# A change to a kernel

A Trainium2 kernel in raw Bass. Each change is traced through the code before it is run; then its result is given, and at the end why.

## The inputs

From the reference program:

~~~python
kernel_name = 'mk_seq_postln_d1_jaxref_r8_fb465f'
_drawn_inputs = setup_inputs
def setup_inputs(seed: int=0):
    np.random.seed(seed)
    _w = jnp.asarray
    def _L0_attn_setup():
        import jax, jax.numpy as jnp
        import numpy as np
        HEADS = 16
        DIM_HEAD = 64
        HEIGHT = 16
        KERNEL = 5
        DILATION = 1
        ALPHA = 32 ** 2
        def stable_softmax(t, axis=-1, alpha=ALPHA):
            t = t / alpha
            t = t - jax.lax.stop_gradient(jnp.max(t, axis=axis, keepdims=True))
            return jax.nn.softmax(t * alpha, axis=axis)
        key = jax.random.key(seed)
        ks = jax.random.split(key, 5)
        b, n, dim = (4, 4097, 128)
        inner = HEADS * DIM_HEAD
        x = jax.random.normal(ks[0], (b, n, dim), dtype=jnp.float32)
        w_qkv = jax.random.normal(ks[1], (dim, 3 * inner), dtype=jnp.float32) * dim ** (-0.5)
        w_out = jax.random.normal(ks[2], (inner, dim), dtype=jnp.float32) * inner ** (-0.5)
        b_out = jax.random.normal(ks[3], (dim,), dtype=jnp.float32) * 0.02
        w_th = jax.random.normal(ks[4], (HEADS, HEADS), dtype=jnp.float32) * HEADS ** (-0.5)
        return {'x': x, 'w_qkv': w_qkv, 'w_out': w_out, 'b_out': b_out, 'w_th': w_th}
    _L0_attn_in = _L0_attn_setup()
    def _L0_ffn_setup():
        import jax, jax.numpy as jnp
        import numpy as np
        EPS = 1e-08
        def _ternary_linear(x, w):
            alpha = jnp.mean(jnp.abs(w))
            w_t = jnp.sign(w) * (jnp.abs(w) > 0.5 * alpha).astype(w.dtype)
            w_q = w + jax.lax.stop_gradient(w_t - w)
            d = x.shape[-1]
            rms = jnp.sqrt(jnp.sum(x * x, axis=-1, keepdims=True)) / jnp.sqrt(jnp.asarray(d, x.dtype))
            x_norm = x / (rms + EPS)
            return jnp.einsum('bsd,fd->bsf', x_norm, w_q)
        key = jax.random.key(seed)
        k1, k2, k3 = jax.random.split(key, 3)
        d_model, d_ff = (128, 512)
        B, S = (4, 512)
        x = jax.random.normal(k1, (B, S, d_model), dtype=jnp.float32)
        w_up = jax.random.normal(k2, (d_ff, d_model), dtype=jnp.float32) * 0.02
        w_down = jax.random.normal(k3, (d_model, d_ff), dtype=jnp.float32) * 0.02
        return {'x': x, 'w_up': w_up, 'w_down': w_down}
    _L0_ffn_in = _L0_ffn_setup()
    _d = {'L0_attn_x': _L0_attn_in['x'], 'L0_attn_w_qkv': _L0_attn_in['w_qkv'], 'L0_attn_w_out': _L0_attn_in['w_out'], 'L0_attn_b_out': _L0_attn_in['b_out'], 'L0_attn_w_th': _L0_attn_in['w_th'], 'L0_ffn_w_up': _L0_ffn_in['w_up'], 'L0_ffn_w_down': _L0_ffn_in['w_down']}
    _x0 = _d['L0_attn_x']
    _d['L0_attn_x'] = jax.random.normal(jax.random.fold_in(jax.random.key(seed), 1), (2, 1024, 128), dtype=_x0.dtype)
    del _x0
    return _d
def setup_inputs(seed=0):
    import zlib
    import numpy as np
    out = dict(_drawn_inputs(seed))
    spreads = {}
    factors = {'L0_attn_b_out': 2.782}
    for name, (base, spread) in spreads.items():
        noise = np.random.default_rng([zlib.crc32(name.encode()), seed]).standard_normal(out[name].shape)
        drawn = base * np.exp(spread * noise) if base else spread * noise
        out[name] = jnp.asarray(drawn.astype(out[name].dtype))
    for name, factor in factors.items():
        out[name] = (out[name] * factor).astype(out[name].dtype)
    return out
~~~

## The kernel

This version passes the check below. Parts that the changes do not touch are left out, as marked.

~~~python
import concourse.bass as bass
from concourse import mybir
from contextlib import ExitStack
F32 = mybir.dt.float32
F32R = mybir.dt.float32r
BF16 = mybir.dt.bfloat16
ALU = mybir.AluOpType
ACT = mybir.ActivationFunctionType
AX = mybir.AxisListType
RADD = bass.bass_isa.ReduceOp.add
B, N, D = 2, 1024, 128
H, DH = 16, 64
INNER = H * DH
FF = 512
P = 128
BLK = 16
SEG = BLK + 1
WIN = 3 * SEG - 1
PITCH = 64
IL = 8
# ... lines 21 to 23 left out
CHUNK = 256
CBLK = CHUNK // BLK
CPAIR = CBLK // 2
STEP_BLK = 4
SLOTS = IBLK // STEP_BLK
TILES = 2 * STEP_BLK
NEG = -float(2.0 ** 100)
LEAD = 2 * BLK
SCALE = float(DH) ** -0.5
EPS_LN, EPS_RMS = 1e-5, 1e-8
TPI = ITER_TOK // P
CT = CHUNK // P
# ... lines 36 to 43 stand in the diff
    ctx = ExitStack()
    with ctx:
        def sb(name, shape, dt=F32):
            return ctx.enter_context(nc.sbuf_tensor(name, shape, dt))
        def sem(name):
            return ctx.enter_context(nc.semaphore(name))
# ... lines 50 to 69 left out
        wdT = sb("wdT", [P, FT, P], F32R)
# ... lines 71 to 81 left out
        gT, gTh, gTl = [sb("gT", [P, FT, CHUNK])], [sb("gTh", [P, FT, CHUNK], F32R)], [sb("gTl", [P, FT, CHUNK], F32R)]
        dS = sb("dS", [P, CHUNK])
        y2 = [sb(f"y2_{i}", [P, CT, P]) for i in range(2)]
        st = sb("st", [P, CT, 6])
        mv = [sb(f"mv{i}", [P, CT, 2]) for i in range(2)]
        st2 = sb("st2", [P, CT, 6])
        mv2 = [sb(f"mv2_{i}", [P, CT, 2]) for i in range(2)]
        var_in = [sb(f"var_in{i}", [P, 2, CT]) for i in range(2)]
        roots = [sb(f"roots{i}", [P, 2, CT]) for i in range(2)]
# ... lines 91 to 96 stand in the diff
            wT = pb("wT", [P, 24, P])
            w_sb = [pb(f"w_sb{i}", [P, INNER]) for i in range(2)]
            PT = pb("PT", [P, H, P])
            wo_p = pb("wo_p", [P, 8, IL, H])
            w_sb.append(pb("w_sb2", [P, INNER]))
            wo_sb = pb("wo_sb", [P, 8, P])
            R = pb("R", [P, H, P])
# ... lines 104 to 106 left out
        with ExitStack() as last:
            gT.append(last.enter_context(nc.sbuf_tensor("gT6", [P, FT, CHUNK], F32)))
            gTh.append(last.enter_context(nc.sbuf_tensor("gTh6", [P, FT, CHUNK], F32R)))
            gTl.append(last.enter_context(nc.sbuf_tensor("gTl6", [P, FT, CHUNK], F32R)))
            gsq = last.enter_context(nc.sbuf_tensor("gsq", [P, FT, CHUNK], F32))
            res.append(last.enter_context(nc.sbuf_tensor("res7", [P, CT, P], F32)))
            y2.append(last.enter_context(nc.sbuf_tensor("y2_7", [P, CT, P], F32)))
        with ExitStack() as attention:
            def ab(name, shape, dt=F32):
                return attention.enter_context(nc.sbuf_tensor(name, shape, dt))
# ... lines 117 to 126 left out
        bank = [ctx.enter_context(nc.psum_tensor(f"bank{i}", [P, 512], F32)) for i in range(8)]
        S_BANK, F_BANK, Y_BANK, T_BANK, C_BANK, O_BANK = 0, [1, 3], [2, 3], 4, [5, 6], 7
        s_xq = [sem(f"s_xq{i}") for i in range(2 * B)]
        s_wqkv = [sem(f"s_wqkv{c}") for c in range(3)]
        s_wout, s_small, s_wff = map(sem, ("s_wout", "s_small", "s_wff"))
        s_ident, s_pool, s_const, s_sel8, s_kron, s_zero = map(sem, (
            "s_ident", "s_pool", "s_const", "s_sel8", "s_kron", "s_zero"))
        s_fill, s_eva, s_evd = map(sem, ("s_fill", "s_evac_act", "s_evac_dve"))
        s_wop, s_x0T, s_raw0, s_pt, s_R = map(sem, ("s_wop", "s_x0T", "s_raw0", "s_pt", "s_R"))
        s_asum, s_thr, s_ternd, s_tern = map(sem, ("s_asum", "s_thr", "s_ternd", "s_tern"))
        s_mask, s_sel = sem("s_mask"), sem("s_sel")
        MASKS = 1 + 4 + 2
        s_raw, s_xwh, s_xwl, s_ones = map(sem, ("s_raw", "s_xw_high", "s_xw_low", "s_ones"))
        s_Y, s_Ye = sem("s_Y"), sem("s_Ye")
        s_S, s_max, s_sub, s_exp, s_sum, s_rec, s_norm = map(sem, (
            "s_S", "s_max", "s_sub", "s_exp", "s_sum", "s_rec", "s_norm"))
        s_T, s_ATh, s_ATl = map(sem, ("s_T", "s_ATh", "s_ATl"))
        s_C, s_CTh, s_CTl = map(sem, ("s_C", "s_CTh", "s_CTl"))
        s_O = sem("s_O")
        s_xr = sem("s_xr")
        f_stage, f_aT, f_res, f_st, f_var, f_vin, f_roots, f_rms, f_inv, f_rn, f_x1n, f_x1 = map(sem, (
            "f_stage", "f_aT", "f_res", "f_st", "f_var", "f_vin", "f_roots", "f_rms", "f_inv", "f_rn", "f_x1n", "f_x1"))
        f_xT, f_xTh, f_xTl, f_up, f_gelu, f_gh, f_gl, f_sq, f_sum = map(sem, (
            "f_xT", "f_xTh", "f_xTl", "f_up", "f_gelu", "f_gh", "f_gl", "f_sq", "f_sum"))
# ... lines 151 to 157 stand in the diff
                 + [("w", i, (2, 3, 4, 5)[i], "ADAD"[i]) for i in range(4)]
                 + [("g", i, (6, 7, 0, 1)[i], "AD") for i in range(4)])
        BETWEEN = [[("x", 1, 4, "AD"), ("w", 4, 5, "A")],
                   [("w", 5, 6, "D")],
                   [("p", 0, 7, "A"), ("p", 1, 1, "D")],
# ... lines 163 to 171 stand in the diff
            return next(n for n, f in enumerate(ALLF) if f[:2] == (kind, i)) + 1
        def read_no(who, kind, i):
            return sum(who in f[3] for f in ALLF[:fill_no(kind, i)])
        def bank_free(eng, kind, i):
            n = fill_no(kind, i) - 1
            for before in reversed(ALLF[:n]):
                if before[2] == ALLF[n][2]:
                    if "A" in before[3]:
                        eng.wait_ge(s_eva, read_no("A", *before[:2]))
                    if "D" in before[3]:
                        eng.wait_ge(s_evd, read_no("D", *before[:2]))
                    return
        def need(eng, semaphore, count):
            if count > 0:
                eng.wait_ge(semaphore, count)
# ... lines 187 to 198 left out
        def rows_done(n):
            return 16 * sum(row_parts(m) for m in range(n + 1))
        def own(n):
            return 2 if n == CHUNKS - 1 else n % 2
# ... lines 203 to 213 stand in the diff
        def up_bank(n, t):
            return bank[UP_BANK.get(n, F_BANK)[t]]
        def at_bank(n):
            return bank[AT_BANK.get(n, F_BANK[1])]
        def dn_bank(n):
            return bank[DN_BANK.get(n, F_BANK[0])]
        def ss_bank(n):
            return bank[O_BANK] if n >= 5 else dn_bank(n)
# ... lines 222 to 238 left out
        def _(sp):
# ... lines 240 to 254 left out
            def window(I, par):
                b = I // 2
                for q in range(2):
                    for a in range(3):
                        s0 = 1 + (I % 2) * ITER_TOK + par * CHUNK + BLK * (q + a - 2)
                        own = slice(64 * q + SEG * a, 64 * q + SEG * a + BLK)
                        if s0 < 1:
                            sp.dma_start(raw[own, 0, :], zrow[0:BLK, :]).then_inc(s_raw, 16)
                            first, last = 1, CPAIR
                        elif s0 + CHUNK > N:
# ... lines 265 to 269 left out
                            first, last = 0, CPAIR - 1
                        else:
                            first, last = 0, CPAIR
# ... lines 273 to 287 left out
            def residual_rows(n):
# ... lines 289 to 292 left out
                else:
                    sp.dma_start(xr[:, 0, :], x[b, t0:t0 + P, :]).then_inc(s_xr, 16)
                    sp.dma_start(xr[0:P - 1, 1, :], x[b, t0 + P:N, :]).then_inc(s_xr, 16)
                    sp.dma_start(xr[P - 1:P, 1, :], x[b, 0:1, :]).then_inc(s_xr, 16)
            def store(n):
                sp.wait_ge(f_out, CT * (n + 1))
                r0 = n // 4 * N
                t0 = r0 + 1 + n % 4 * CHUNK
                if n % 4 < 3:
                    sp.dma_start(flat[t0:t0 + CHUNK, :].rearrange("(m p) c -> p m c", p=P), y2[own(n)][:, :, :]).then_inc(f_store[own(n)], 16)
                else:
                    sp.dma_start(flat[t0:t0 + P, :], y2[own(n)][:, 0, :]).then_inc(f_store[own(n)], 16)
                    sp.dma_start(flat[t0 + P:r0 + N, :], y2[own(n)][0:P - 1, 1, :]).then_inc(f_store[own(n)], 16)
                    sp.dma_start(flat[r0:r0 + 1, :], y2[own(n)][P - 1:P, 1, :]).then_inc(f_store[own(n)], 16)
            def next_window(c):
                sp.wait_ge(s_xwl, c)
                window(*divmod(c, 2))
            residual_rows(0)
            for c in range(1, CHUNKS):
# ... lines 312 to 315 left out
                    residual_rows(c - 2)
            store(CHUNKS - 5)
            residual_rows(CHUNKS - 2)
            residual_rows(CHUNKS - 1)
# ... lines 320 to 328 stand in the diff
        @block.gpsimd
        def _(pool):
            nc.gpsimd.memset(ident[:, :], 0.0).then_inc(s_pool, 1)
            pool.wait_ge(s_pool, 1)
# ... lines 333 to 342 left out
            for r in range(2):
                for f in range(2):
                    own = m[0:IL, r, f, :, 2 * SEG:WIN]
                    nc.gpsimd.affine_select(out=own, in_=own, compare_op=ALU.is_ge, fill=NEG, base=IL * f,
# ... lines 347 to 357 left out
            def rows_high(c):
                pool.wait_ge(s_raw, landed(c))
                need(pool, s_C, 8 * (c - 1))
                nc.gpsimd.tensor_copy(xw[c % 2][used, :, 0, :], raw[used, :, :]).then_inc(s_xwh, 1)
            def rows_low(c):
                pool.wait_ge(s_xwh, c + 1)
                nc.gpsimd.tensor_tensor(xw[c % 2][used, :, 1, :], raw[used, :, :], f32(xw[c % 2][used, :, 0, :]),
                                        ALU.subtract).then_inc(s_xwl, 1)
# ... lines 366 to 378 left out
            def hidden_low(n, t):
                pool.wait_ge(f_gh, 2 * n + t + 1)
                need(pool, f_dn, n)
                o = slice(2 * t, 2 * t + 2)
                tt(gTl[n == 6][:, o, :], gT[n == 6][:, o, :], f32(gTh[n == 6][:, o, :]), ALU.subtract).then_inc(f_gl, 1)
            def hidden_root(n):
                pool.wait_ge(f_hss, n + 1)
                tt(hroot[:, :], hss[:, :], exps[:, 1, :], ALU.pow).then_inc(f_hroot, 1)
            def last_root(n):
                pool.wait_ge(f_var2, n + 1)
                need(pool, f_out, CT * (n - 1))
                tt(rstd2[n % 2][:, :], var2[:, :], exps[:, 0, :], ALU.pow).then_inc(f_rstd2, 1)
            for s in range(STEPS):
                for n, k in ffn(s):
                    if k == 4:
                        hidden_low(n, 0)
                        hidden_low(n, 1)
                    if k == 5:
                        hidden_root(n)
                normalise(s)
                for n, k in ffn(s):
                    if k == 0:
# ... lines 401 to 412 stand in the diff
            last_root(5)
            hidden_root(6)
            hidden_root(7)
            last_root(6)
            last_root(7)
        @block.scalar
        def _(act):
# ... lines 420 to 426 left out
            def fills(fs):
                for kind, i, bk, who in fs:
                    if "A" not in who:
                        continue
                    act.wait_ge(s_fill, fill_no(kind, i))
                    if kind == "x":
                        copy(xTh[:, 512 * (i % 3):512 * (i % 3) + 512], bank[bk][:, :]).then_inc(s_eva, 1)
                    elif kind == "w":
                        copy(wT[:, 4 * i:4 * i + 4, :], bank[bk][:, :].rearrange("p (t c) -> p t c", t=4)).then_inc(s_eva, 1)
                    elif kind == "g":
                        hs = heads(i)
                        copy(Gh[:, hs[0]:hs[-1] + 1:2, :], bank[bk][:, :].rearrange("p (t c) -> p t c", t=4),
                             scale=SCALE).then_inc(s_eva, 1)
                    elif kind == "p":
                        hs = heads(i)
                        copy(PT[:, hs[0]:hs[-1] + 1:2, :], bank[bk][:, :].rearrange("p (t c) -> p t c", t=4)).then_inc(s_eva, 1)
                    elif kind == "m":
                        o = Mh[:, :, 32 * i:32 * i + 32].rearrange("p h (a b) -> p a h b", b=IL)
                        copy(o, bank[bk][:, :].rearrange("p (a h b) -> p a h b", a=4, b=IL)).then_inc(s_eva, 1)
                    elif kind == "t":
                        copy(wuT[:, :], bank[bk][:, :]).then_inc(s_eva, 1)
# ... lines 448 to 453 left out
            def ct_hi(s):
                if s % 4 == 0:
                    need(act, s_O, s // 4 - 1)
                for q in range(2):
                    act.wait_ge(s_C, 2 * s + 1 + q)
                    copy(ct_view(CTh[s // 4 % 2], s % 4, q), c_view(s, q)).then_inc(s_CTh, 1)
# ... lines 460 to 470 left out
            def stage(n):
                act.wait_ge(s_O, n + 1)
                need(act, f_aT, n)
                add_bias = lambda o, i: nc.scalar.activation(o, i, ACT.Identity, bias=b_sb[:, 0:1])
                if n % 4 < 3:
                    add_bias(attnS[:, :], bank[O_BANK][:, 0:CHUNK]).then_inc(f_stage, 1)
                else:
                    add_bias(attnS[:, 0:CHUNK - 1], bank[O_BANK][:, 0:CHUNK - 1])
                    add_bias(attnS[:, CHUNK - 1:CHUNK], bosT[:, n // 4:n // 4 + 1]).then_inc(f_stage, 1)
            def x1_hi(n):
                act.wait_ge(f_xT, n + 1)
                need(act, f_up, 2 * n)
                copy(x1Th[:, :], at_bank(n)[:, 0:CHUNK]).then_inc(f_xTh, 1)
            def gelu(n, t):
                act.wait_ge(f_up, 2 * n + t + 1)
                need(act, f_ss, {6: 0, 7: 6}.get(n, n))
                nc.scalar.activation(gT[n == 6][:, 2 * t:2 * t + 2, :], up_bank(n, t)[:, :].rearrange("p (f c) -> p f c", f=2),
                                     ACT.Gelu).then_inc(f_gelu, 1)
            def hidden_high(n, t):
                act.wait_ge(f_gelu, 2 * n + t + 1)
                need(act, f_dn, n if n < 6 else 0)
                o = slice(2 * t, 2 * t + 2)
                copy(gTh[n == 6][:, o, :], gT[n == 6][:, o, :]).then_inc(f_gh, 1)
            def squares(n, t):
                act.wait_ge(f_gelu, 2 * n + t + 1)
# ... lines 496 to 498 left out
                else:
                    act.wait_ge(f_ss, n)
                nc.scalar.activation(squared(n)[:, o, :], gT[n == 6][:, o, :], ACT.Square).then_inc(f_sum, 1)
            def down_out(n):
# ... lines 503 to 513 stand in the diff
                    ct_hi(s - LAG - 1)
                if s >= LAG:
                    at_hi(s - LAG)
                y_out(s, 0)
# ... lines 518 to 520 left out
                for n, k in ffn(s):
                    if k == 4:
                        squares(n, 0)
                        squares(n, 1)
                y_out(s, 1)
# ... lines 526 to 571 stand in the diff
        def _(dve):
            v = nc.vector
            dve.wait_ge(s_ident, 1)
            v.tensor_reduce(sel8[:, :], ident[:, :].rearrange("p (g k) -> p k g", k=IL), AX.X, ALU.add).then_inc(s_sel8, 1)
            def fills(fs):
                for kind, i, bk, who in fs:
                    if "D" not in who:
                        continue
                    dve.wait_ge(s_fill, fill_no(kind, i))
                    if kind == "x":
                        dve.wait_ge(s_eva, read_no("A", kind, i))
# ... lines 583 to 590 left out
                        v.tensor_tensor(xTl[:, o], bank[bk][:, :], f32(xTh[:, o]), ALU.subtract).then_inc(s_evd, 1)
# ... lines 592 to 635 left out
            def ternary():
# ... lines 637 to 639 left out
                for k in range(2):
                    v.scalar_tensor_tensor(out=w_ff[:, k, :], in0=w_ff[:, k, :], scalar=tsum[:, 4 + k:5 + k],
                                           in1=tern[:, k, :], op0=ALU.is_gt, op1=ALU.subtract).then_inc(s_tern, 1)
            def ct_lo(s):
                for q in range(2):
                    dve.wait_ge(s_CTh, 2 * s + 1 + q)
                    v.tensor_tensor(ct_view(CTl[s // 4 % 2], s % 4, q), c_view(s, q),
                                    ct_view(f32(CTh[s // 4 % 2][:, :, :]), s % 4, q), ALU.subtract).then_inc(s_CTl, 1)
            def at_lo(s):
                dve.wait_ge(s_ATh, s + 1)
                v.tensor_tensor(AT[:, 1, :], bank[T_BANK][:, :], f32(AT[:, 0, :]),
                                ALU.subtract).then_inc(s_ATl, 1)
            def shift(s):
# ... lines 653 to 657 left out
                v.tensor_tensor(E[k][:, :, 0:WIN], scores, mx[k][:, :].unsqueeze(2).broadcast_to([P, TILES, WIN]),
                                ALU.subtract).then_inc(s_sub, 1)
# ... lines 660 to 662 left out
                v.tensor_reduce(sm[k][:, :], E[k][:, :, 0:WIN], AX.X, ALU.add).then_inc(s_sum, 1)
                dve.wait_ge(s_sum, s + 1)
                v.reciprocal(rc[k][:, :], sm[k][:, :]).then_inc(s_rec, 1)
# ... lines 666 to 671 stand in the diff
                for i in range(CT):
                    v.bn_stats(st[:, i, :], res[own(n)][:, i, :]).then_inc(f_st, 1)
                dve.wait_ge(f_st, CT * (n + 1))
# ... lines 675 to 677 left out
                need(dve, f_roots, n - 1)
                v.tensor_scalar(var_in[n % 2][:, 0, :], mv[n % 2][:, :, 1], EPS_LN, None, ALU.add).then_inc(f_vin, 1)
                v.tensor_copy(var_in[n % 2][:, 1, :], mv[n % 2][:, :, 1]).then_inc(f_vin, 1)
            def up_input(n):
                dve.wait_ge(f_roots, n + 1)
                for i in range(CT):
                    v.scalar_tensor_tensor(out=rms[:, i:i + 1], in0=roots[n % 2][:, 1, i:i + 1], scalar=roots[n % 2][:, 0, i:i + 1],
                                           in1=eps_rms[:, i:i + 1], op0=ALU.mult, op1=ALU.add).then_inc(f_rms, 1)
                dve.wait_ge(f_rms, CT * (n + 1))
                v.reciprocal(inv[:, :], rms[:, :]).then_inc(f_inv, 1)
                dve.wait_ge(f_inv, n + 1)
                v.tensor_tensor(rn[:, :], inv[:, :], roots[n % 2][:, 0, :], ALU.mult).then_inc(f_rn, 1)
                dve.wait_ge(f_rn, n + 1)
                for i in range(CT):
                    v.tensor_scalar(x1n[:, i, :], res[own(n)][:, i, :], mv[n % 2][:, i, 0:1], rn[:, i:i + 1], ALU.subtract,
                                    ALU.mult).then_inc(f_x1n, 1)
            def layernorm(n):
                for i in range(CT):
                    v.tensor_scalar(res[own(n)][:, i, :], res[own(n)][:, i, :], mv[n % 2][:, i, 0:1], roots[n % 2][:, 0, i:i + 1], ALU.subtract,
                                    ALU.mult).then_inc(f_x1, 1)
# ... lines 698 to 700 left out
            def hidden_high(n, t):
                dve.wait_ge(f_gelu, 2 * n + t + 1)
                need(dve, f_dn, n)
                o = slice(2 * t, 2 * t + 2)
                v.tensor_copy(gTh[n == 6][:, o, :], gT[n == 6][:, o, :]).then_inc(f_gh, 1)
            def hidden_low(n, t):
                dve.wait_ge(f_gh, 2 * n + t + 1)
                need(dve, f_dn, n)
                o = slice(2 * t, 2 * t + 2)
                v.tensor_tensor(gTl[n == 6][:, o, :], gT[n == 6][:, o, :], f32(gTh[n == 6][:, o, :]), ALU.subtract).then_inc(f_gl, 1)
            def hidden_sum(n):
                dve.wait_ge(f_ss, n + 1)
                need(dve, f_hroot, n)
                v.tensor_scalar(hss[:, :], ss_bank(n)[:, CHUNK:CHUNK + CT], 1.0 / FF, None, ALU.mult).then_inc(f_hss, 1)
            def second_sum(n):
                dve.wait_ge(f_hroot, n + 1)
                dve.wait_ge(f_back, n + 1)
                v.tensor_scalar(hden[:, :], hroot[:, :], EPS_RMS, None, ALU.add).then_inc(f_hden, 1)
                dve.wait_ge(f_hden, n + 1)
                v.reciprocal(hinv[:, :], hden[:, :]).then_inc(f_hinv, 1)
                dve.wait_ge(f_hinv, n + 1)
                dve.wait_ge(f_x1, CT * (n + 1))
                need(dve, f_store[own(n)], stored(n) - 16 * row_parts(n))
                for i in range(CT):
                    v.scalar_tensor_tensor(out=y2[own(n)][:, i:i + 1, :], in0=dn_bank(n)[:, P * i:P * i + P].unsqueeze(1),
                                           scalar=hinv[:, i:i + 1], in1=res[own(n)][:, i:i + 1, :],
                                           op0=ALU.mult, op1=ALU.add).then_inc(f_y2, 1)
            def second_norm(n):
                for i in range(CT):
                    dve.wait_ge(f_y2, CT * n + 1 + i)
                    v.bn_stats(st2[:, i, :], y2[own(n)][:, i, :]).then_inc(f_st2, 1)
                dve.wait_ge(f_st2, CT * (n + 1))
                for i in range(CT):
                    v.bn_aggr(mv2[n % 2][:, i, :], st2[:, i, :]).then_inc(f_agg2, 1)
# ... lines 735 to 750 stand in the diff
                    dve.wait_ge(s_pt, 16)
                if s > LAG:
                    ct_lo(s - LAG - 1)
                if s >= LAG:
                    at_lo(s - LAG)
                for n, k in ffn(s):
                    if k == 5:
                        hidden_sum(n)
                    if k == 1:
                        up_input(n)
                shift(s)
                for n, k in ffn(s):
                    if k == 5:
                        second_sum(n)
                    if k == 2:
                        layernorm(n)
# ... lines 767 to 773 stand in the diff
                        residual(n)
                    if k == 6:
# ... lines 776 to 816 stand in the diff
            mm = nc.tensor.matmul
            def split3(o, wh, wl, rh, rl, start=True, stop=True, **k):
                mm(o, wh, rh, start=start, stop=False, **k)
                mm(o, wh, rl, start=False, stop=False, **k)
                return mm(o, wl, rh, start=False, stop=stop, **k)
            def y_part(bk, chunk_cols, h0):
                for n in range(2):
                    ins = split3(bank[bk][:, CHUNK * n:CHUNK * (n + 1)], Gh[:, h0 + n, :], Gl[:, h0 + n, :],
                                 xTh[:, chunk_cols], xTl[:, chunk_cols])
                ins.then_inc(s_Y, 1)
            def fills(fs):
                for kind, i, bk, who in fs:
# ... lines 829 to 833 left out
                    if kind == "x":
# ... lines 835 to 837 left out
                        for k in range(4):
                            ins = nc.tensor.transpose(bnk[:, P * k:P * k + P], xq[:, 4 * i + k, :], ident[:, :])
                    elif kind == "w":
                        pe.wait_ge(s_wqkv[i // 2], 16)
                        for k in range(4):
                            c = P * (4 * (i % 2) + k)
                            ins = nc.tensor.transpose(bnk[:, P * k:P * k + P], w_sb[i // 2][:, c:c + P], ident[:, :])
                    elif kind == "g":
# ... lines 846 to 848 left out
                        for k in range(4):
                            h, lo, hi = heads(i - 1)[k] // 2, slice(0, DH), slice(DH, P)
                            pair = mm(even[:, P * k:P * k + P], wT[lo, h, :], wT[lo, 8 + h, :], start=True, stop=True)
                            ins = mm(bnk[:, P * k:P * k + P], wT[hi, h, :], wT[hi, 8 + h, :], start=True, stop=True)
                        pair.then_inc(s_fill, 1)
                    elif kind == "p":
# ... lines 855 to 858 left out
                        for k in range(4):
# ... lines 860 to 862 left out
                            ins = mm(bnk[:, P * k:P * k + P], wo_p[hi, h, :, :].rearrange("p a b -> p (a b)"),
                                     wT[hi, 16 + h, :], start=True, stop=True)
                        pair.then_inc(s_fill, 1)
                    elif kind == "m":
# ... lines 867 to 869 left out
                        for k in range(4):
                            ins = mm(bnk[:, P * k:P * k + P], R[:, 4 * i + k, :], kron[:, :], start=True, stop=True)
                    elif kind == "t":
                        pe.wait_ge(s_tern, 2)
                        for k in range(4):
                            ins = nc.tensor.transpose(bnk[:, P * k:P * k + P], w_ff[:, i, P * k:P * k + P], ident[:, :])
                    elif kind == "a":
                        pe.wait_ge(s_asum, 2)
                        pe.wait_ge(s_ones, 1)
                        ins = mm(bnk[:, 0:2], ones[:, :], tsum[:, 0:2], start=True, stop=True)
                    elif kind == "v0":
                        pe.wait_ge(s_x0T, 16 * B)
                        for k in range(8):
                            for lo in (0, 64):
                                c = P * k + lo
                                ins = mm(bnk[lo:lo + 64, 2 * k:2 * k + 2], w_sb[2][:, c:c + 64], x0T[:, :],
                                         start=True, stop=True)
                    elif kind == "bos":
                        pe.wait_ge(s_evd, read_no("D", "v0", 0))
                        for k in range(8):
                            for lo in (0, 64):
                                ins = mm(bnk[lo:lo + 64, 0:2], wo_sb[:, k, lo:lo + 64], v0T[:, 2 * k:2 * k + 2],
# ... lines 892 to 907 left out
            def transposes(s):
                pe.wait_ge(s_norm, s + 1)
                need(pe, s_ATl, s)
                for r in range(2):
                    for f in range(2):
                        o = bank[T_BANK][:, 256 * r:256 * r + 256].rearrange("p (h s) -> p h s", s=BLK)
                        k = 4 * r + 2 * f
                        ins = nc.tensor.transpose(o[:, :, IL * f:IL * f + IL],
                                                  E[s % 2][:, k:k + 2, :].rearrange("p t w -> p (t w)"), ident[:, :])
                ins.then_inc(s_T, 1)
            def scores(s):
# ... lines 919 to 930 left out
                if s % (2 * SLOTS) == 0:
                    ins = mm(bank[S_BANK][:, 0:TILES * WIN], sel[:, :], mask[:, :], start=False, stop=True, skip_group_check=True)
                else:
                    late = slice(2 * SEG - 1, WIN)
                    ins = mm(bank[S_BANK][:, 0:TILES * WIN].rearrange("p (t w) -> p t w", w=WIN)[:, :, late], sel[:, :],
# ... lines 936 to 938 left out
            def c_part(s):
# ... lines 940 to 946 left out
                for r in range(2):
                    m, col = 2 * (s % 4) + r, slice(256 * r, 256 * r + 256)
                    for n, (a, c) in enumerate(((0, 0), (1, 0), (0, 1))):
                        ins = []
                        for q in range(2):
                            row = slice(64 * q, 64 * q + WIN)
                            ins.append(mm(c_bank(s, q)[:, col], xw[s // 4 % 2][row, m, c, :], AT[row, a, col],
                                          start=(n == 0), stop=(n == 2)))
                for i in ins:
                    i.then_inc(s_C, 1)
            def o_part(n, p):
                if p == 0:
                    pe.wait_ge(s_CTl, 8 * (n + 1))
                    need(pe, f_stage, n)
                for h in range(4 * p, 4 * p + 4):
                    ins = split3(bank[O_BANK][:, 0:CHUNK], Mh[:, h, :], Ml[:, h, :], CTh[n % 2][:, h, :], CTl[n % 2][:, h, :],
                                 start=(h == 0), stop=(h == H - 1))
                if p == 3:
                    ins.then_inc(s_O, 1)
            def attn_back(n):
                pe.wait_ge(f_stage, n + 1)
                if n < 6:
                    need(pe, f_gelu, 2 * n)
                for i in range(CT):
                    ins = nc.tensor.transpose(at_bank(n)[:, P * i:P * i + P], attnS[:, P * i:P * i + P], ident[:, :])
                ins.then_inc(f_aT, 1)
            def x1_T(n):
                pe.wait_ge(f_x1n, CT * (n + 1))
                for i in range(CT):
# ... lines 976 to 984 stand in the diff
                    mm(o, w, x1Th[:, :], start=True, stop=False)
# ... lines 986 to 996 stand in the diff
                for i in range(CT):
                    ins = nc.tensor.transpose(dn_bank(n)[:, P * i:P * i + P], dS[:, P * i:P * i + P], ident[:, :])
                ins.then_inc(f_back, 1)
            def square_sum(n):
                pe.wait_ge(f_sum, 2 * n + 2)
                need(pe, f_hss, n)
                for i in range(CT):
                    for t in range(FT):
                        for lo in range(0, P, 32):
                            ins = mm(ss_bank(n)[lo:lo + 32, CHUNK + i:CHUNK + i + 1],
                                     squared(n)[:, t, P * i + lo:P * i + lo + 32], ones[:, 0:1],
                                     start=(t == 0), stop=(t == FT - 1), skip_group_check=True)
                ins.then_inc(f_ss, 1)
            def queries(s, b):
                if s < STEPS - 4:
# ... lines 1012 to 1014 left out
            for s in range(STEPS):
                if s == LAG:
                    pe.wait_ge(s_eva, read_no("A", "p", 2))
                    pe.wait_ge(s_evd, read_no("D", "p", 3))
# ... lines 1019 to 1025 stand in the diff
                        down_back(n)
                        square_sum(n)
                    if k == 0:
                        attn_back(n)
                    if k == 2:
# ... lines 1031 to 1077 stand in the diff
def kernel(**inputs):
    import numpy as np
    import concourse.bacc as bacc
    from concourse.bass_utils import run_bass_kernel_spmd
    nc = bacc.Bacc("TRN2", target_bir_lowering=False, num_devices=1)
    arrays, args = {}, []
    for name in _INS:
        a = np.ascontiguousarray(inputs[name])
        arrays[f"in_{name}"] = a
        args.append(nc.dram_tensor(f"in_{name}", a.shape, mybir.dt.from_np(a.dtype), kind="ExternalInput").ap())
    out = nc.dram_tensor("out", (B, N, D), F32, kind="ExternalOutput").ap()
# ... lines 1089 to 1092 left out
~~~

## The check

Each version is built for the chip and then run in the instruction-level simulator with its race detector on. The run must end, and the outputs must be finite and agree with the reference within bounds. A version can fail by a data race, a semaphore race, a deadlock, NaN or inf, wrong values, a read of memory that it has not written, or a refusal by the build. The simulator fills memory that was never written with NaN and refuses most reads of bytes that still belong to an earlier tile.

## Change 1, to the kernel above

~~~diff
--- before.py
+++ after.py
@@ -36,8 +36,7 @@
 CHUNKS = B * N // CHUNK
 STEPS = CHUNKS * 4
 LAG = 2
-O_LAG = 6
-F_LAG = 10
+O_LAG = 7
 NT = B * N // P
 FT = FF // P
 def attention_ffn(nc, x, w_qkv, w_out, b_out, w_th, w_up, w_down, out, pt_rows):
@@ -91,6 +90,7 @@
         rms, inv, rn, hss, hroot, hden, hinv, var2 = [sb(name, [P, CT]) for name in (
             "rms", "inv", "rn", "hss", "hroot", "hden", "hinv", "var2")]
         rstd2 = [sb(f"rstd2_{i}", [P, CT]) for i in range(2)]
+        shift2 = [sb(f"shift2_{i}", [P, CT]) for i in range(2)]
         with ExitStack() as prep:
             def pb(name, shape, dt=F32):
                 return prep.enter_context(nc.sbuf_tensor(name, shape, dt))
@@ -151,7 +151,7 @@
         f_dn, f_dS, f_back, f_hss, f_hroot, f_hden, f_hinv, f_y2, f_st2, f_agg2, f_var2, f_rstd2, f_out = map(sem, (
             "f_dn", "f_dS", "f_back", "f_hss", "f_hroot", "f_hden", "f_hinv", "f_y2", "f_st2", "f_agg2", "f_var2",
             "f_rstd2", "f_out"))
-        f_ss = sem("f_square_sum")
+        f_ss, f_shift2, f_out7 = map(sem, ("f_square_sum", "f_shift2", "f_out_last"))
         f_store = [sem(f"f_store{i}") for i in range(3)]
         s_eps = sem("s_eps")
         FILLS = ([("x", 0, 0, "AD")]
@@ -163,9 +163,10 @@
                    [("p", 2, 4, "A"), ("p", 3, 5, "D")]]
         IN_STEP = [[("a", 0, 1, "D"), ("v0", 0, 7, "D")],
                    [("x", 2, 1, "AD"), ("bos", 0, 7, "D")],
-                   [("t", 0, 1, "A"), ("t", 1, 7, "D")],
+                   [],
+                   [("t", 0, 1, "A"), ("t", 1, 3, "D")],
                    [("m", 0, 7, "AD"), ("m", 1, 1, "AD")],
-                   [("m", 2, 7, "AD"), ("m", 3, 1, "AD")],
+                   [("m", 2, 3, "AD"), ("m", 3, 7, "AD")],
                    [("x", 3, 1, "AD")]]
         ALLF = FILLS + sum(BETWEEN, []) + sum(IN_STEP, [])
         def fill_no(kind, i):
@@ -203,11 +204,12 @@
         def stored(n):
             return 16 * sum(row_parts(m) for m in range(n + 1) if own(m) == own(n))
         def o_parts(s):
-            if s < 30:
+            if s < 28:
                 return [divmod(s - O_LAG, 4)] if s >= O_LAG else []
-            return [(6, 2 * (s - 30)), (6, 2 * (s - 30) + 1)]
+            return {28: [(5, 1), (5, 2)], 29: [(5, 3)], 30: [(6, 0)], 31: [(6, 1)]}[s]
+        FIRST = [11 + 4 * n for n in range(5)] + [30]
         def ffn(s):
-            return [(n, s - F_LAG - 4 * n) for n in range(6) if 0 <= s - F_LAG - 4 * n < (8 if n < 5 else 1)]
+            return [(n, s - first) for n, first in enumerate(FIRST) if -1 <= s - first < (8 if n < 5 else 1)]
         UP_BANK = {6: (0, 2), 7: (6, 5)}
         AT_BANK = {6: 4, 7: 5}
         DN_BANK = {6: 4, 7: 6}
@@ -320,9 +322,9 @@
             for n in range(CHUNKS - 4, CHUNKS - 1):
                 store(n)
             n = CHUNKS - 1
-            sp.wait_ge(f_out, CT * n + 1)
+            sp.wait_ge(f_out7, 1)
             sp.dma_start(flat[B * N - CHUNK + 1:B * N - P + 1, :], y2[own(n)][:, 0, :]).then_inc(f_store[own(n)], 16)
-            sp.wait_ge(f_out, CT * n + 2)
+            sp.wait_ge(f_out7, 2)
             sp.dma_start(flat[B * N - N:B * N - N + 1, :], y2[own(n)][P - 1:P, 1, :]).then_inc(f_store[own(n)], 16)
             for n in range(CHUNKS - 3, CHUNKS):
                 sp.wait_ge(f_store[own(n)], stored(n))
@@ -401,12 +403,14 @@
                         variance_roots(n)
                     if k == 6:
                         last_root(n)
-                c = s // 4
-                if s % 4 == 0 and c > 0:
-                    rows_high(c)
-                if s % 4 == 1 and c > 0:
-                    rows_low(c)
+                if s % 4 == 2 and s < STEPS - 2:
+                    rows_high((s + 2) // 4)
+                if s % 4 == 0 and s > 0:
+                    rows_low(s // 4)
+            hidden_root(4)
             variance_roots(6)
+            hidden_low(5, 0)
+            hidden_low(5, 1)
             last_root(4)
             variance_roots(7)
             hidden_root(5)
@@ -503,11 +507,13 @@
                 act.wait_ge(f_dn, n + 1)
                 need(act, f_back, n)
                 copy(dS[:, :], dn_bank(n)[:, 0:CHUNK]).then_inc(f_dS, 1)
+            def result(n):
+                act.wait_ge(f_shift2, n + 1)
+                for i in range(CT):
+                    nc.scalar.activation(y2[own(n)][:, i, :], y2[own(n)][:, i, :], ACT.Identity, scale=rstd2[n % 2][:, i:i + 1],
+                                         bias=shift2[n % 2][:, i:i + 1]).then_inc(f_out, 1)
             act.wait_ge(s_small, 32)
             for s in range(STEPS):
-                for n, k in ffn(s):
-                    if k == 0:
-                        stage(n)
                 if s == LAG + 1:
                     act.wait_ge(s_pt, 16)
                 if s > LAG:
@@ -526,46 +532,56 @@
                 if s < len(IN_STEP):
                     fills(IN_STEP[s])
                 for n, k in ffn(s):
-                    if k == 4:
+                    if k == 4 and n < 4:
                         down_out(n)
                     if k == 1:
                         x1_hi(n)
                     if k == 3:
                         hidden_high(n, 0)
                         hidden_high(n, 1)
+                    if k == -1:
+                        stage(n)
                     if k == 2:
                         gelu(n, 0)
                         gelu(n, 1)
+                    if k == 7:
+                        result(n)
             at_hi(30)
             ct_hi(29)
-            stage(6)
             at_hi(31)
             ct_hi(30)
+            down_out(4)
+            ct_hi(31)
+            stage(6)
             x1_hi(5)
-            ct_hi(31)
             gelu(5, 0)
             gelu(5, 1)
             hidden_high(5, 0)
             hidden_high(5, 1)
             x1_hi(6)
             stage(7)
+            result(4)
             gelu(6, 0)
             gelu(6, 1)
+            hidden_high(6, 0)
+            hidden_high(6, 1)
             squares(5, 0)
             squares(5, 1)
-            hidden_high(6, 0)
-            hidden_high(6, 1)
+            x1_hi(7)
             down_out(5)
-            x1_hi(7)
+            gelu(7, 0)
+            gelu(7, 1)
             squares(6, 0)
+            hidden_high(7, 0)
+            hidden_high(7, 1)
             squares(6, 1)
             down_out(6)
-            gelu(7, 0)
-            gelu(7, 1)
             squares(7, 0)
             squares(7, 1)
             down_out(7)
-            act.wait_ge(f_out, CT * CHUNKS)
+            result(5)
+            result(6)
+            act.wait_ge(f_out7, 2)
             flat = out.rearrange("b n c -> (b n) c")
             act.dma_start(flat[B * N - P + 1:B * N, :], y2[own(7)][0:P - 1, 1, :]).then_inc(f_store[own(7)], 16)
         @block.vector
@@ -666,6 +682,8 @@
             def residual(n):
                 dve.wait_ge(f_aT, n + 1)
                 dve.wait_ge(s_xr, rows_done(n))
+                if n < CHUNKS - 1:
+                    need(dve, f_y2, CT * (n - 1))
                 v.tensor_tensor(res[own(n)][:, :, :], at_bank(n)[:, 0:CHUNK].rearrange("p (t c) -> p t c", t=CT),
                                 xr[:, :, :], ALU.add).then_inc(f_res, 1)
                 dve.wait_ge(f_res, n + 1)
@@ -735,16 +753,21 @@
                 dve.wait_ge(f_agg2, CT * (n + 1))
                 need(dve, f_rstd2, n)
                 v.tensor_scalar(var2[:, :], mv2[n % 2][:, :, 1], EPS_LN, None, ALU.add).then_inc(f_var2, 1)
+            def result_shift(n):
+                dve.wait_ge(f_rstd2, n + 1)
+                need(dve, f_out, CT * (n - 1))
+                v.scalar_tensor_tensor(out=shift2[n % 2][:, :], in0=mv2[n % 2][:, :, 0], scalar=-1.0, in1=rstd2[n % 2][:, :],
+                                       op0=ALU.mult, op1=ALU.mult).then_inc(f_shift2, 1)
             def result(n):
                 dve.wait_ge(f_rstd2, n + 1)
                 for i in range(CT):
-                    v.tensor_scalar(y2[own(n)][:, i, :], y2[own(n)][:, i, :], mv2[n % 2][:, i, 0:1], rstd2[n % 2][:, i:i + 1], ALU.subtract,
-                                    ALU.mult).then_inc(f_out, 1)
+                    v.tensor_scalar(y2[own(n)][:, i, :], y2[own(n)][:, i, :], mv2[n % 2][:, i, 0:1], rstd2[n % 2][:, i:i + 1],
+                                    ALU.subtract, ALU.mult).then_inc(f_out7, 1)
             dve.wait_ge(s_eps, 1)
             for s in range(STEPS):
                 for n, k in ffn(s):
                     if k == 7:
-                        result(n)
+                        result_shift(n)
                     if k == 2:
                         x1_lo(n)
                 if s == LAG + 1:
@@ -767,7 +790,7 @@
                 total(s)
                 if s < len(IN_STEP):
                     fills(IN_STEP[s])
-                if s == 1:
+                if s == 2:
                     ternary()
                 for n, k in ffn(s):
                     if k == 0:
@@ -776,41 +799,39 @@
                         second_norm(n)
             at_lo(30)
             ct_lo(29)
-            up_input(5)
             at_lo(31)
             ct_lo(30)
+            ct_lo(31)
+            hidden_sum(4)
+            up_input(5)
+            second_sum(4)
             x1_lo(5)
-            ct_lo(31)
             residual(6)
-            second_norm(4)
             layernorm(5)
             up_input(6)
-            hidden_low(5, 0)
-            hidden_low(5, 1)
-            result(4)
+            second_norm(4)
             x1_lo(6)
             layernorm(6)
+            result_shift(4)
             residual(7)
+            up_input(7)
             hidden_low(6, 0)
             hidden_low(6, 1)
-            up_input(7)
             hidden_sum(5)
             x1_lo(7)
+            layernorm(7)
             second_sum(5)
             second_norm(5)
-            layernorm(7)
             hidden_sum(6)
-            hidden_high(7, 0)
+            result_shift(5)
             hidden_low(7, 0)
-            hidden_high(7, 1)
             hidden_low(7, 1)
-            result(5)
             second_sum(6)
+            second_norm(6)
             hidden_sum(7)
-            second_norm(6)
+            result_shift(6)
             second_sum(7)
             second_norm(7)
-            result(6)
             result(7)
         @block.tensor
         def _(pe):
@@ -976,9 +997,9 @@
                     ins = nc.tensor.transpose(at_bank(n)[:, P * i:P * i + P], x1n[:, i, :], ident[:, :])
                 ins.then_inc(f_xT, 1)
             def up(n, t):
-                pe.wait_ge(f_xTl, n + 1)
                 if n < 6 and t == 0:
                     need(pe, f_y2, CT * n)
+                pe.wait_ge(f_xTl, n + 1)
                 for f in range(2):
                     o = up_bank(n, t)[:, CHUNK * f:CHUNK * f + CHUNK]
                     w = wuT[:, P * (2 * t + f):P * (2 * t + f) + P]
@@ -986,11 +1007,11 @@
                     ins = mm(o, w, x1Tl[:, :], start=False, stop=True)
                 ins.then_inc(f_up, 1)
             def down(n):
-                pe.wait_ge(f_gelu, 2 * n + 2)
+                o = dn_bank(n)[:, 0:CHUNK]
                 for k in range(FT):
                     pe.wait_ge(f_gl, 2 * n + k // 2 + 1)
-                    mm(dn_bank(n)[:, 0:CHUNK], wdT[:, k, :], gTh[n == 6][:, k, :], start=(k == 0), stop=False)
-                    ins = mm(dn_bank(n)[:, 0:CHUNK], wdT[:, k, :], gTl[n == 6][:, k, :], start=False, stop=(k == FT - 1))
+                    mm(o, wdT[:, k, :], gTh[n == 6][:, k, :], start=(k == 0), stop=False)
+                    ins = mm(o, wdT[:, k, :], gTl[n == 6][:, k, :], start=False, stop=(k == FT - 1))
                 ins.then_inc(f_dn, 1)
             def down_back(n):
                 pe.wait_ge(f_dS, n + 1)
@@ -1019,7 +1040,7 @@
                 if s >= LAG:
                     transposes(s - LAG)
                 scores(s)
-                if s == F_LAG:
+                if s == FIRST[0]:
                     pe.wait_ge(s_evd, read_no("D", "x", 3))
                 for n, k in ffn(s):
                     if k == 5:
@@ -1031,47 +1052,52 @@
                         up(n, 0)
                         up(n, 1)
                 queries(s, 0)
-                if s < len(IN_STEP):
-                    fills(IN_STEP[s])
                 if s == O_LAG:
                     pe.wait_ge(s_eva, read_no("A", "m", 3))
                     pe.wait_ge(s_evd, read_no("D", "m", 3))
                 for part in o_parts(s):
                     o_part(*part)
                 for n, k in ffn(s):
-                    if k == 4:
+                    if k == 4 and n < 4:
                         down(n)
                     if k == 1:
                         x1_T(n)
                 queries(s, 1)
+                if s < len(IN_STEP):
+                    fills(IN_STEP[s])
                 if s >= LAG:
                     c_part(s - LAG)
             transposes(30)
+            down(4)
             c_part(30)
             transposes(31)
-            x1_T(5)
+            o_part(6, 2)
             c_part(31)
+            o_part(6, 3)
+            down_back(4)
+            square_sum(4)
             attn_back(6)
             o_part(7, 0)
+            x1_T(5)
+            o_part(7, 1)
             up(5, 0)
             up(5, 1)
-            o_part(7, 1)
             o_part(7, 2)
             x1_T(6)
             o_part(7, 3)
+            attn_back(7)
             up(6, 0)
-            attn_back(7)
             up(6, 1)
             down(5)
             square_sum(5)
-            down_back(5)
             x1_T(7)
-            down(6)
             up(7, 0)
             up(7, 1)
+            down_back(5)
+            down(6)
+            down(7)
             square_sum(6)
             down_back(6)
-            down(7)
             square_sum(7)
             down_back(7)
 _INS = ["L0_attn_x", "L0_attn_w_qkv", "L0_attn_w_out", "L0_attn_b_out", "L0_attn_w_th", "L0_ffn_w_up", "L0_ffn_w_down"]
~~~

### Trace

1. The hunks, in order.
   - O_LAG goes from 6 to 7, and F_LAG is removed.
   - `shift2` is added, two [P, 2] fp32 buffers.
   - Semaphores `f_shift2` and `f_out7` are added.
   - IN_STEP: an empty step 2 is inserted; t1 and m2 move to bank 3, m3 to bank 7.
   - `o_parts`, `FIRST` and `ffn` are rewritten, and k may now be -1.
   - SP waits on `f_out7` for chunk 7.
   - Pool: `rows_high` and `rows_low` run earlier, and the tail order changes.
   - ACT: a new `result`, `stage` at k = -1, `down_out` only for n < 4 in the loop, and a new tail including `hidden_high(7)`.
   - DVE: a wait in `residual`, a new `result_shift`, `result` increments `f_out7`, `ternary` at step 2, and a new tail.
   - PE: waits in `up` are swapped, the `f_gelu` wait in `down` is dropped, fills come after `queries(s, 1)`, and there is a new tail.

2. Schedule of the output parts. `divmod(s - 7, 4)` gives (0,0) at s=7, (2,3) at s=18 and (5,0) at s=27. Then come (5,1), (5,2), (5,3), (6,0) and (6,1), and the tail holds (6,2), (6,3) and (7,0) to (7,3). Every part occurs once. `stage(n)` runs at s = 10+4n for n < 5, the step of (n,3), and `stage(5)` at 29, the step of (5,3). `o_part(n,0)` waits `s_CTl` for 8(n+1). For n=0 that is `ct_lo(3)`, issued at step 6, so this closes.

3. Does bank 3 collide with the queries? `up(n,1)` writes bank 3 at k=2, before `queries(s,1)` on PE. ACT runs `y_out(s,1)` before `gelu(n,1)`. A steady-state query in bank 3 would overwrite hidden values not yet read, so steady queries cannot use it if the earlier version is right; the lines of `queries` themselves are left out. m2 follows t1 through `bank_free`, if the omitted fill lines call it. The wait for m3 at s == O_LAG covers all m reads before `o_part` and the later `attn_back(0)`. Nothing printed shows a collision.

4. Does the earlier `rows_high` overwrite live data? For c=1 it runs at s=2, for c=4 at s=14, for c=7 at s=26. `need(pool, s_C, 8 * (c - 1))` protects the earlier reader of `xw[c % 2]`. Whether `xw[1]` shares bytes with a prep buffer is decided in the left-out allocation lines, so this stays open and carries no weight.

5. New ACT `result`. It reads `shift2` and `rstd2` as [P,1] operands; the Trainium skill's ScalarE page allows scale and bias as per-partition pointer operands. It computes y·rstd + (−mean·rstd), the same value as before. `act.wait_ge(f_shift2, n + 1)` orders it behind DVE's `result_shift(n)`, which waits `f_rstd2`. Overwriting `shift2[n % 2]` needs `f_out` 2(n−1), the end of result(n−2), and `last_root(n)` has the same guard. For n=7, `last_root(7)` waits for 12, met by `result(5)`. `f_out` ends at 14, which is what `store(6)` waits for. `f_out7` reaches 2 through DVE's `result(7)`, matching the SP and ACT waits. The counts close.

6. Dropped wait in `down`. Bank 1 is both `up_bank(n,0)` and `dn_bank(n)` for n < 6. `pe.wait_ge(f_gl, 2n + 1)` follows `f_gh` 2n+1, which follows `gelu(n,0)`, the reader of bank 1. For n=7 the bank is 6, again half 0. The wait was redundant.

7. ACT's `hidden_high(7)` has `need(act, f_dn, n if n < 6 else 0)`, so no wait of its own guards `gTh[0]`, which `down(5)` reads. ACT's earlier `down_out(5)` waits `f_dn` 6, which orders it. `gelu(7)` waits `f_ss` 6, and PE issues `square_sum(5)` before `x1_T(7)`. `x1n` is overwritten by `up_input(7)`, and DVE's `x1_lo(6)` before it waits on `f_xTh` 7, behind `x1_T(6)`. These close.

8. Tail up to chunk 6. DVE `hidden_sum(4)` needs PE `square_sum(4)`, which needs ACT `squares(4)` at step 31. `second_sum(4)` needs `hidden_root(4)` and `down_back(4)`, both available. Pool's `variance_roots(6)` follows DVE `residual(6)`, and Pool `hidden_low(5)` follows ACT `hidden_high(5)`. ACT's `result(4)` needs `result_shift(4)`, then `last_root(4)`, with no dependence on `gelu(6)`. DVE `hidden_low(6,0)` needs `f_gh` 13 and `f_dn` 6, both reachable. `x1_lo(7)` and `up(7, ...)` proceed, then `down_back(5)` and DVE's `second_sum(5)` and `second_norm(5)`. No cycle up to here.

9. Tail after that. PE now issues `down_back(5)`, `down(6)`, `down(7)`, `square_sum(6)`, `down_back(6)`. DVE issues `second_norm(5)`, `hidden_sum(6)`, `result_shift(5)`, `hidden_low(7, 0)`, `hidden_low(7, 1)`. Can `down(7)` and `hidden_sum(6)` both get through?
   - `down(7)` executes `pe.wait_ge(f_gl, 2 * n + k // 2 + 1)`: for k=0 that is `f_gl` ≥ 15.
   - Increments of `f_gl` are two per chunk. Pool gives chunks 0 to 4 in the loop and chunk 5 in the tail, making 12; DVE `hidden_low(6, ...)` makes 14. The 15th comes only from DVE `hidden_low(7, 0)`.
   - That call stands behind `hidden_sum(6)`, which executes `dve.wait_ge(f_ss, n + 1)`, so `f_ss` ≥ 7.
   - `f_ss` is incremented only by `ins.then_inc(f_ss, 1)` in `square_sum`. Chunks 0 to 3 in the loop and 4 and 5 in the tail make 6. The 7th is `square_sum(6)`, queued on PE behind `down(7)`.

10. Could either queue pass its blocked wait? The Trainium skill's TensorE page lets PE pull only LDWEIGHTS ahead, while matmuls stay in program order, and VectorE is strict FIFO. So `square_sum(6)` cannot overtake `down(7)`, nor `hidden_low(7,0)` overtake `hidden_sum(6)`. The old PE order had `square_sum(6)` before `down(7)`, which kept this chain open. ACT cannot help: `hidden_high(7)` raises `f_gh` only, and `squares(6, ...)` raises `f_sum` only.

11. Remaining places. Pool stops at `hidden_root(6)` for lack of `f_hss` 7. ACT passes `down_out(6)`, since `f_dn` 7 and `f_back` 6 arrive, and then blocks by `down_out(7)` at the latest. SP waits for `f_out` beyond 10. All are consequences of the same cycle.

12. Weighing. The two-engine cycle PE `down(7)` → DVE `hidden_low(7, 0)` → DVE `hidden_sum(6)` → PE `square_sum(6)` → PE `down(7)` rests wholly on printed lines and holds on every schedule. The open overlap question of step 4 is only possible. The forecast is a hang near the end of the kernel.

Verdict before the run: it deadlocks (chance of passing: 3 in 100).

### Result

The version deadlocked.

~~~text
DeadlockException: Deadlock detected!
simulate(): machine quiescent with 24 timeline(s) still parked — deadlock:
  core 0 I-1078: parked on SemWait { wait: SyncWait { sync_type: semaphore, id: 185, ant_name: Some("f_square_sum"), wait_mode: sem_ge_imm, wait_value: Some(7), wait_reg: None }, receive_overhead_ns: 8 }
  core 0 I-176: parked on SemWait { wait: SyncWait { sync_type: semaphore, id: 184, ant_name: Some("f_out"), wait_mode: sem_ge_imm, wait_value: Some(12), wait_reg: None }, receive_overhead_ns: 0 }
  core 0 I-1998: parked on SemWait { wait: SyncWait { sync_type: semaphore, id: 185, ant_name: Some("f_square_sum"), wait_mode: sem_ge_imm, wait_value: Some(7), wait_reg: None }, receive_overhead_ns: 11 }
  core 0 I-414: parked on SemWait { wait: SyncWait { sync_type: semaphore, id: 175, ant_name: Some("f_hss"), wait_mode: sem_ge_imm, wait_value: Some(7), wait_reg: None }, receive_overhead_ns: 35 }
  core 0 I-5283: parked on SemWait { wait: SyncWait { sync_type: semaphore, id: 169, ant_name: Some("f_gl"), wait_mode: sem_ge_imm, wait_value: Some(15), wait_reg: None }, receive_overhead_ns: 29 }
[cut]
~~~

## Trying a fix

Steps 9 and 10 found this. The printed `f_gl` 15 is PE's `down(7)`; the two `f_square_sum` 7 waits are DVE's `hidden_sum(6)` and likely ACT's `squares(7, 0)`; `f_hss` 7 and `f_out` 12 follow. The message is cut. `square_sum(6)` has to precede `down(7)`.

~~~diff
--- before.py
+++ after.py
@@ -1096,6 +1096,6 @@
             down_back(5)
             down(6)
+            square_sum(6)
             down(7)
-            square_sum(6)
             down_back(6)
             square_sum(7)
~~~

`square_sum(6)` needs `f_sum` 14 and `f_hss` 6, from `squares(6, 1)` and `hidden_sum(5)`, neither behind `down(7)`. Then `f_ss` 7 frees `hidden_sum(6)`, `hidden_low(7, 0)` and `down(7)`; `down_back(6)` is needed only by the later `second_sum(6)`. The sums use bank 7, `down(7)` bank 6, and no count changes. What remains is the open overlap of step 4 and any wrong value that the hang hid, so passing is likely but not sure. Chance of passing: 83 in 100.

The patched version passed the check.

The pass confirms that the hang is gone and that nothing behind it fails the check; the patched version was not run on a chip. The swap cures the cycle and gives up only `down(7)` ahead of `square_sum(6)`. The forecast's "needed only by the later `second_sum(6)`" is false: ACT's `down_out(7)` also waits, `need(act, f_back, n)`. By the code, moving DVE's `hidden_low(7, ...)` before `hidden_sum(6)` would also serve.

## Why change 1 failed

The deciding rule is that a queue cannot pass its own blocked wait. The Trainium skill's TensorE page has PE pull only LDWEIGHTS ahead and lists VectorE as strict FIFO. A chip would therefore hang on the failing version too (not run). Before the change, `square_sum(6)` stood ahead of `down(7)` on PE, so `hidden_sum(6)` could finish without it.

The trace in hindsight. Steps 9 and 10 decided it, and both hold: step 9 by its counts of `f_gl` and `f_ss`, step 10 by closing the escape through reordering. The message bears out step 11's Pool and SP stops. ACT's stop "by `down_out(7)` at the latest" is likely two calls earlier, at `squares(7, 0)`.

Step 3 rested partly on left-out lines of `queries` and the fills. Step 7's wait of `x1_lo(6)` on `f_xTh` also stands in left-out lines. The deadlock did not settle the overlap doubt of step 4; the patched version keeps that Pool schedule and passed, so the check finds no fault in it.

To carry over. When the issue order of unrolled tail calls is changed on several engines, count for each wait the increments issued before it, then check whether the missing one sits behind a blocked call whose own wait needs something queued after the first.
